# A change to a kernel

A Trainium2 kernel in raw Bass for eight cores. Each change is traced through the code before it is run; then its result is given, and at the end why.

## The inputs

From the reference program:

~~~python
kernel_name = 'mk_decoder_preln_d1_seqx_r8_8889a7'
~~~

The reference program's inputs, by name, type and shape, before any split over the cores:

~~~text
x: float32 [8, 256, 256]
ctx_2048: float32 [8, 1601, 256]
L0_attn_Wq: float32 [256, 2048]
L0_attn_Wk: float32 [256, 512]
L0_attn_Wv: float32 [256, 512]
L0_attn_Wo: float32 [2048, 256]
L0_xattn_q_w: float32 [256, 256]
L0_xattn_q_b: float32 [256]
L0_xattn_k_w: float32 [256, 256]
L0_xattn_k_b: float32 [256]
L0_xattn_v_w: float32 [256, 256]
L0_xattn_v_b: float32 [256]
L0_xattn_k_img_w: float32 [256, 256]
L0_xattn_k_img_b: float32 [256]
L0_xattn_v_img_w: float32 [256, 256]
L0_xattn_v_img_b: float32 [256]
L0_xattn_o_w: float32 [256, 256]
L0_xattn_o_b: float32 [256]
L0_xattn_norm_q_w: float32 [256]
L0_xattn_norm_k_w: float32 [256]
L0_xattn_norm_k_img_w: float32 [256]
L0_ffn_Wr: float32 [256, 8]
L0_ffn_Wg: float32 [8, 256, 256]
L0_ffn_Wu: float32 [8, 256, 256]
L0_ffn_Wd: float32 [8, 256, 256]
~~~

## The kernel

This version passes the check below. Parts that the changes do not touch are left out, as marked.

~~~python
import concourse.bass as bass
from concourse import mybir
from contextlib import ExitStack
F32 = mybir.dt.float32
BF16 = mybir.dt.bfloat16
F32R = mybir.dt.float32r
I32 = mybir.dt.int32
ALU = mybir.AluOpType
ACT = mybir.ActivationFunctionType
X_AXIS = mybir.AxisListType.X
P = 128
CORES, S, D = 8, 256, 256
NT = S // P
FT = D // P
LN_EPS, RMS_EPS = 1e-5, 1e-6
HQ, HKV, HD, WIN = 16, 4, 128, 64
NBLK = S // WIN
NSTEP = NBLK * 2
P_RING = 4
NH, XD = 16, 16
N_TXT, N_IMG = 1344, 257
NKEY = N_TXT + N_IMG
KT_TILES = -(-NKEY // P)
LAST = NKEY - (KT_TILES - 1) * P
MIX = N_TXT // P
HALF = N_TXT - MIX * P
NG = 4
HH = NH // 2
PHASES = [(0, 0), (1, 0), (0, 1), (1, 1)]
NPH = len(PHASES)
XSTEP = NPH * KT_TILES
PARTS = [(0, 0), (1, 0), (2, 0), (0, 1), (1, 1), (0, 2), (1, 2)]
QSLOT = [(0, 3), (3, 5), (5, 7)]
NPART = len(PARTS)
KROWS = XD * NPART
XROWS = KROWS + 2
MAXN = N_TXT // 3
MAX_CHUNKS = [(0, MAXN), (MAXN, MAXN), (2 * MAXN, MAXN), (N_TXT, N_IMG)]
NCHK = len(MAX_CHUNKS)
NO_SCORE = -3e38
XP_RING = 3
KW_RING = 3
CHUNKS = [(0, 2), (2, 4), (4, 6), (6, 8), (8, 10), (10, 11), (11, 13)]
NCH = len(CHUNKS)
NORM_BATCHES = [(0, 6), (6, 13)]
VW = XD + 1
E, F = 8, 256
W_RING = 4
W_RAW = 2
NEWTON = 3
def kinds_of(t):
    return [(0, 0, P)] if t < MIX else [(0, 0, HALF), (1, HALF, P)] if t == MIX else [(1, 0, key_count(t))]
def chunk_of(t):
    return next((j, t - t0) for j, (t0, t1) in enumerate(CHUNKS) if t0 <= t < t1)
def v_slots(t):
    return (t,) if t < MIX else (MIX, MIX + 1) if t == MIX else (t + 1,)
def key_count(t):
    return LAST if t == KT_TILES - 1 else P
def chunk_keys(j):
    return CHUNKS[j][0] * P, min(CHUNKS[j][1] * P, NKEY)
def key_kinds(j):
    k0, k1 = chunk_keys(j)
    return [(w, max(k0, a), min(k1, b)) for w, a, b in ((0, 0, N_TXT), (1, N_TXT, NKEY)) if max(k0, a) < min(k1, b)]
COPIED = [(0, 2, 3, 5, 6), (3,), (3,), (3,)]
COPIES = [(ph, h) for ph in range(NPH) for h in COPIED[ph]]
def maxima(ph):
    out, behind = [], []
    for h in range(HH):
        units = [("mx", ph, h, c) for c in range(NCHK)]
        out += units[:2] + behind + units[2:]
        behind = [("hm", ph, h)] if h in COPIED[ph] else []
    return out + behind
FRONT = [(("ak", 0), 0), (("ak", 1), 1), (("aq", 0), 1), (("aq", 1), 1), (("ak", 2), 1), (("ak", 3), 2), (("vt", 0), 1), (("vt", 1), 0),
         (("aq", 2), 1), (("aq", 3), 2), (("aq", 4), 1), (("kind",), 0), (("aq", 5), 1), (("aq", 6), 0), (("aq", 7), 0)]
class Context:
    def __init__(self):
        self.made, self.squared = 0, 0
        self.after = [(6, g) for g in ([("kr", 0)], [], [("sc", 0)], [("kt", 0), ("sc", 1), ("ks", 0)],
                                       [("kp", 0), ("kt", 1), ("sc", 2), ("ks", 1)], [("kp", 1), ("kt", 2), ("ks", 2)])]
        self.after += [(13, g) for g in ([("kr", 1), ("kp", 2)], [], [("sc", 3)], [("kt", 3), ("sc", 4)],
                                         [("ks", 3), ("kt", 4), ("sc", 5)], [("ks", 4), ("kt", 5), ("kp", 3), ("sc", 6)],
                                         [("ks", 5), ("kt", 6), ("kp", 4)], [("ks", 6), ("kp", 5)],
                                         [("kp", 6), ("krow",)] + [("kd", g) for g in range(NG)])]
    def product(self):
        t = self.made
        self.made += 1
        j, i = chunk_of(t)
        last = t + 1 == CHUNKS[j][1]
        return [("kv", t)] + self.squares(t) + ([("ct", j + 2)] if last and j + 2 < NCH else [])
    def squares(self, until):
        out = [("sq", t) for t in range(self.squared, until)]
        self.squared = until
        return out
    def next(self):
        if not self.after or self.after[0][0] > self.made:
            return []
        need, group = self.after.pop(0)
        return (self.squares(need) if self.squared < need else []) + group
def schedule():
    context = Context()
    ev = [("ln",), ("ct", 0)] + context.product() + [("xt",), ("ct", 1)]
    for e, keys in FRONT:
        for _ in range(keys):
            ev += context.product()
        ev += [e] + context.next()
    early = maxima(0)
    def some(n):
        return [early.pop(0) for _ in range(min(n, len(early)))]
    behind = {3: [("o", 0, 0), ("o", 0, 1)], 4: [("o", 0, 2), ("o", 0, 3), ("x1", 0)], 5: [("xa", 0), ("xT", 0)], 6: [("q", 0), ("qsq", 0)],
# ... lines 110 to 120 left out
    ev += [("o", 1, 0), ("o", 1, 1), ("v", NSTEP - 1), ("qx", 0, 0), ("qx", 0, 1)]
    ev += [("o", 1, 2), ("qx", 0, 2), ("qx", 0, 3)] + some(8) + [("o", 1, 3)] + some(4) + [("x1", 1)]
    ev += some(5) + [("xa", 1)] + some(2) + [("xT", 1)] + some(2) + [("q", 1), ("qsq", 1)]
    ev += some(len(early)) + [("mred", 0), ("mpost", 0), ("qr", 1), ("wd", 0), ("wd", 1), ("wrd",), ("xb", 0), ("xb", 1)]
    mid = {s: [] for s in range(XSTEP)}
    end = {s: [] for s in range(XSTEP + 1)}
    for ph in range(1, NPH):
        s0, s1 = max(0, KT_TILES * (ph - 1) - 3), KT_TILES * ph - 3
        units = maxima(ph)
        for i, e in enumerate(units):
            at, part = divmod(i * (s1 - s0) * 3 // len(units), 3)
            (mid if part == 0 else end)[s0 + at].append(e)
        end[s1 - 1] += [("mred", ph)]
        end[s1] += [("mpost", ph)]
    for at, steps in ((2, [("qx", 1, 0), ("qx", 1, 1)]), (4, [("qx", 1, 2), ("qx", 1, 3)])):
        end[at] += steps
    for ph in range(NPH - 1):
        mid[KT_TILES * (ph + 1) + 2] += [("otr", ph)]
    for at, steps in ((30, [("atr", 0)]), (32, [("oproj", 0)]), (33, [("ln3", 0)]), (35, [("cT", 0)])):
        end[at] += steps
    for e, at in ((0, 14), (1, 24), (2, 32), (3, 40)):
        end[at] += [("ws", e), ("wd", e + W_RAW)]
    end[45] += [("wr",)]
# ... lines 144 to 147 left out
        if s and s % KT_TILES == 0:
            ev += [("oev", s // KT_TILES - 1)]
        ev += end[s]
    ev += [("pv", XSTEP - 1), ("oev", NPH - 1), ("otr", NPH - 1), ("atr", 1), ("oproj", 1), ("ln3", 1), ("cT", 1)]
    for e in range(E + 1):
        if e < E:
            ev += [("gu", e)]
# ... lines 155 to 163 left out
                ev += [("wd", e - 1 + W_RING + W_RAW)]
    return ev
SCHEDULE = schedule()
MISC1 = dict.fromkeys(("ct", "kv", "kt", "xT", "q", "qx", "mx", "mpost"), (6, 7))
MISC3 = dict.fromkeys(("mx", "mpost", "xT", "q", "qx", "otr", "atr", "oproj", "cT"), (4, 5, 7))
BANKS = [MISC1 | dict.fromkeys(("xt", "ak", "aq", "vt", "v"), (4, 5)) | {"s": (0, 1), "t": (2, 3)},
         MISC1 | {"v": (4,), "o": (5,), "s": (0, 1), "t": (2, 3), "mx": (0, 1, 2, 3)},
         MISC3 | {"st": (0, 2), "gu": (0, 2), "router": (7,), "dn": (4, 5)}]
O_BANK = 6
def bank_uses():
    used, turn, place, stretch, before = [0] * 8, {}, {}, 0, None
# ... lines 175 to 187 left out
PLACE, USED_BEFORE = bank_uses()
def decoder_layer(nc, a, out):
    ctx = ExitStack()
    with ctx:
        def sb(name, shape, dt=F32, stack=ctx):
            return stack.enter_context(nc.sbuf_tensor(name, shape, dt))
        def sem(name):
            return ctx.enter_context(nc.semaphore(name))
        X = sb("X", [P, NT, D])
        ident = sb("ident", [P, P])
# ... lines 198 to 209 left out
        Vc = sb("Vc", [P, KT_TILES + 1, NH, VW])
        ks01_made = sb("ks01_made", [P, 4 * NKEY])
        ks23_wq = sb("ks23_wq", [P, 4 * NKEY])
        KS = [m[:, :].bitcast(BF16).rearrange("p (g h n) -> p g h n", g=2, h=4) for m in (ks01_made, ks23_wq)]
        QS = sb("QS", [P, NG, 4, S], BF16)
# ... lines 215 to 220 left out
        qparts = sb("qparts", [P, NT, NH, NPART, XD], BF16)
        sumsq_q = sb("sumsq_q", [P, NT])
        q_rstd = sb("q_rstd", [P, NT])
        xmax = sb("xmax", [P, NPH, HH, NCHK])
        mtop = sb("mtop", [P, 2, HH])
        mneg = sb("mneg", [P, 2 * HH])
        mT = sb("mT", [2 * HH, P], BF16)
        junk = sb("junk", [P, D])
        with ExitStack() as sa:
            XT = sb("XT", [P, FT, S], stack=sa)
# ... lines 231 to 237 left out
            XN = made[:, at[5]:at[5] + NT * D].rearrange("p (t n) -> p t n", t=NT)
# ... lines 239 to 243 left out
            VT = wv_vt[:, FT * HKV * HD:].rearrange("p (h n) -> p h n", h=HKV)
            kw = wv_vt[:, 0:KW_RING * FT * 2 * P].rearrange("p (r f n) -> p r f n", r=KW_RING, f=FT)
            wo = sb("wo", [P, HQ, D], stack=sa)
            QT = sb("QT", [P, NBLK, HQ, WIN], stack=sa)
            KT = sb("KT", [P, HKV, S], stack=sa)
            V = sb("V", [P, 3, HKV * HD], stack=sa)
            PA = sb("PA", [P, P_RING, 512], stack=sa)
            PT = sb("PT", [P, 2, 512], stack=sa)
            OT = sb("OT", [P, HQ, S], stack=sa)
# ... lines 253 to 263 left out
        with ExitStack() as sc:
            attnT = sb("attnT", [P, FT, S], stack=sc)
            XN3 = sb("XN3", [P, NT, D], stack=sc)
# ... lines 267 to 270 left out
            PX = sb("PX", [P, XP_RING, 2, 512], stack=sc)
            Osb = sb("Osb", [P, 2, S], stack=sc)
            copied = sb("copied", [P, 2, NCHK - 1, MAXN], BF16, stack=sc)
            attn = sb("attn", [P, NT, D], stack=sc)
            oinv = sb("oinv", [P, 2, 2, 4], stack=sc)
            otmp = sb("otmp", [P, 2, 2, 64], stack=sc)
# ... lines 277 to 289 left out
        psum = ctx.enter_context(nc.psum_tensor("psum", [P, 8, 512], F32))
# ... lines 291 to 312 left out
        copied_part, copied_max = sem("copied_part"), sem("copied_max")
        mneg_ready, m_rows = sem("mneg_ready"), sem("m_rows")
        pv_done, o_evac, attn_part = sem("pv_done"), sem("o_evac"), sem("attn_part")
# ... lines 316 to 318 left out
        c_xn, c_xhi, c_shift, c_exp = sem("c_xn"), sem("c_xhi"), sem("c_shift"), sem("c_exp")
# ... lines 320 to 322 left out
        def wait_full(eng, *e):
            b, n = PLACE[e]
            eng.wait_ge(bank_full[b], n + 1)
        def wait_read(eng, *e):
            b, n = PLACE[e]
            eng.wait_ge(bank_free[b], n + 1)
        def wait_all_read(eng, steps):
            last = {}
            for e in steps:
                b, n = PLACE[e]
                last[b] = max(last.get(b, 0), n + 1)
            for b, n in sorted(last.items()):
                eng.wait_ge(bank_free[b], n)
        def link_on(eng, semaphore):
            count = [0]
            def link(ins):
                count[0] += 1
                ins.then_inc(semaphore, 1)
                eng.wait_ge(semaphore, count[0])
            return link
        @block.sync
        def _(sp):
            def load_heads(w, n, h0, h1, done):
                sp.dma_start(w[:, :, h0 * HD:h1 * HD],
                             a[n][:, h0 * HD:h1 * HD].rearrange("(f p) n -> p f n", p=P)).then_inc(done, 16)
            def wt(name):
                return a[name].rearrange("(f p) n -> p f n", p=P)
            c_ = a["ctx"]
            def load_text(t0, t1, done):
                sp.dma_start(ctxk[:, t0:t1, :], c_[N_IMG + t0 * P:N_IMG + t1 * P, :].rearrange("(t p) d -> p t d", p=P)).then_inc(done, 16)
# ... lines 353 to 355 left out
            def load_kv(i, s):
                sp.dma_start(xkv_w[i][:, :, 0:D], wt(f"wT_k{s}")).then_inc(load_xkv[i], 16)
                sp.dma_start(xkv_w[i][:, :, D:2 * D], wt(f"wT_v{s}")).then_inc(load_xkv[i], 16)
                sp.dma_start(xkv_b[i][:, 0:D], a[f"L0_xattn_k{s}_b"].partition_broadcast(P)).then_inc(load_xkv[i], 16)
                sp.dma_start(xkv_b[i][:, D:2 * D], a[f"L0_xattn_v{s}_b"].partition_broadcast(P)).then_inc(load_xkv[i], 16)
# ... lines 361 to 386 left out
            for e in SCHEDULE:
                kind_, arg = e[0], e[1:]
                if kind_ == "krow":
                    sp.wait_ge(kind_cast, 1)
                    wait_all_read(sp, [("kv", t) for t in range(KT_TILES)])
                    wait_all_read(sp, [("ak", k) for k in range(2)])
                    sp.wait_ge(k_split, NCH)
                    for half in range(2):
                        sp.dma_start(KS[half][KROWS:XROWS, :, :, :].rearrange("p g h n -> p (g h) n"),
                                     kind.unsqueeze(1).to_broadcast([2, NH // 2, NKEY])).then_inc(kind_rows, 16)
                elif kind_ == "kd":
                    g = arg[0]
                    half, r = divmod(g, 2)
                    for i, (pk, _) in enumerate(PARTS):
                        sp.dma_start(KS[half][XD * i:XD * (i + 1), r, :, :], kp[64 * r:64 * r + 64, pk, half, :]).then_inc(ks_loaded[g], 16)
                elif kind_ == "mpost":
                    wait_read(sp, *e)
                    half, qt = PHASES[arg[0]]
                    sp.dma_start(QS[KROWS:XROWS, 2 * half:2 * half + 2, :, qt * P:(qt + 1) * P].rearrange("p g h n -> p (g h) n"),
                                 mT[:, :]).then_inc(m_rows, 16)
                elif kind_ == "wrd":
                    sp.dma_start(wr[:, :, :], a["L0_ffn_Wr"].rearrange("(f p) n -> p f n", p=P)).then_inc(load_r, 16)
                    sp.dma_start(tri[:, :, :], a["c_tri"]).then_inc(load_r, 16)
# ... lines 410 to 423 left out
        def _(pe):
            def product(dst, stationary, moving, first, last):
                for k, (s_, m_) in enumerate(((0, 0), (0, 1), (1, 0))):
                    mm = pe.matmul(dst, stationary(s_), moving(m_), start=first and k == 0, stop=last and k == 2)
                return mm
            def project(dst, w, head):
                for f in range(FT):
                    mm = pe.matmul(dst, w[:, f, head * HD:(head + 1) * HD], XT[:, f, :], start=(f == 0), stop=(f == FT - 1))
                return mm
            pe.wait_ge(load_ident, 16)
            OBv = bank[O_BANK].rearrange("p (k q) -> p k q", k=2)
            for e in SCHEDULE:
# ... lines 436 to 561 left out
                                       identb[:, :], start=True, stop=True)
                    mm.then_inc(done, 1)
                elif kind_ == "mx":
                    ph, h, c = arg
                    half, qt = PHASES[ph]
                    g = 2 * half + h // 4
                    if (h % 4, c) == (0, 0):
                        pe.wait_ge(ks_loaded[g], 16 * NPART)
                        wait_read(pe, "qx", qt, g)
                    k0, kn = MAX_CHUNKS[c]
                    pe.matmul(dst[:, 0:kn], QS[0:KROWS, g, h % 4, qt * P:(qt + 1) * P], KS[half][0:KROWS, h // 4, h % 4, k0:k0 + kn],
                              start=True, stop=True).then_inc(done, 1)
                elif kind_ == "mpost":
                    pe.wait_ge(mneg_ready, arg[0] + 1)
                    pe.transpose(dst[0:2 * HH, 0:P], mneg[:, :], ident[:, :]).then_inc(done, 1)
                elif kind_ == "st":
                    s = arg[0]
                    ph, t = divmod(s, KT_TILES)
                    half, qt = PHASES[ph]
                    kn = key_count(t)
                    if s < 2:
                        pe.wait_ge(bank_free[b + 1], USED_BEFORE[b + 1])
                    if s == 0:
                        pe.wait_ge(kind_rows, 32)
                    if t == 0:
                        pe.wait_ge(m_rows, 16 * (ph + 1))
                    for h in range(HH):
                        mm = pe.matmul(psum[0:kn, b + h // 4, (h % 4) * P:(h % 4 + 1) * P], KS[half][0:XROWS, h // 4, h % 4, t * P:t * P + kn],
                                       QS[0:XROWS, 2 * half + h // 4, h % 4, qt * P:(qt + 1) * P], start=True, stop=True)
                    mm.then_inc(done, 1)
                elif kind_ == "pv":
                    s = arg[0]
                    ph, t = divmod(s, KT_TILES)
                    half = PHASES[ph][0]
                    kn = key_count(t)
                    if s == 0:
                        pe.wait_ge(bank_free[O_BANK], USED_BEFORE[O_BANK])
                        wait_all_read(pe, [("kv", k) for k in range(KT_TILES)])
                    if t == 0 and ph:
                        pe.wait_ge(o_evac, ph)
                    wait_read(pe, "st", s)
                    for v in v_slots(t):
                        for h in range(HH):
                            gg, r = divmod(h, 4)
                            mm = pe.matmul(OBv[32 * r:32 * r + VW, v // (MIX + 1), gg * P:(gg + 1) * P], Vc[0:kn, v, HH * half + h, :],
                                           PX[0:kn, s % XP_RING, gg, r * P:(r + 1) * P],
                                           start=(v == 0 and gg == 0), stop=(v == KT_TILES and gg == 1), skip_group_check=True,
                                           tile_position=(0, 32 * r))
                    mm.then_inc(pv_done, 1)
                elif kind_ == "otr":
                    pe.wait_ge(o_evac, arg[0] + 1)
                    for kd in range(2):
                        for gg in range(2):
                            o = (2 * kd + gg) * P
                            mm = pe.transpose(dst[:, o:o + P], Osb[:, kd, gg * P:(gg + 1) * P], ident[:, :])
                    mm.then_inc(done, 1)
                elif kind_ == "atr":
                    u = arg[0]
                    pe.wait_ge(attn_part, 2 * (u + 1))
                    for f in range(FT):
                        mm = pe.transpose(dst[:, f * P:(f + 1) * P], attn[:, u, f * P:(f + 1) * P], ident[:, :])
                    mm.then_inc(done, 1)
                elif kind_ == "oproj":
                    u = arg[0]
                    pe.wait_ge(load_xo, 32)
                    wait_read(pe, "atr", u)
                    for f in range(FT):
                        mm = pe.matmul(dst[:, 0:D], attnT[:, f, u * P:(u + 1) * P], xo_w[:, f, :], start=(f == 0), stop=(f == FT - 1))
                    mm.then_inc(done, 1)
                elif kind_ == "cT":
                    u = arg[0]
                    pe.wait_ge(c_xn, u + 1)
                    for f in range(FT):
                        mm = pe.transpose(dst[:, f * P:(f + 1) * P], XN3[:, u, f * P:(f + 1) * P], ident[:, :])
                    mm.then_inc(done, 1)
# ... lines 637 to 643 left out
                elif kind_ == "gu":
                    ex = arg[0]
                    if ex == 0:
                        wait_all_read(pe, [("cT", u) for u in range(NT)])
                    pe.wait_ge(w_lo, ex + 1)
                    for j in range(2):
# ... lines 650 to 663 left out
        def _(act):
            act.wait_ge(sums_cleared, 2)
            for e in SCHEDULE:
# ... lines 667 to 727 left out
                elif kind_ == "xT":
                    u = arg[0]
                    wait_full(act, *e)
                    act.activation(xT[:, :, u * P:(u + 1) * P], src[:, 0:D].rearrange("p (f n) -> p f n", f=FT), ACT.Copy).then_inc(done, 1)
                elif kind_ == "qsq":
                    u = arg[0]
                    wait_read(act, "q", u)
                    if u == 0:
                        act.wait_ge(sq_done, KT_TILES)
                    else:
                        act.wait_ge(qsq_done, u)
                    act.activation(junk[:, :], qraw[:, u, :], ACT.Square, accum_out=sumsq_q[:, u:u + 1]).then_inc(qsq_done, 1)
                elif kind_ == "qr":
                    u = arg[0]
                    for i, (s0, s1) in enumerate(QSLOT):
                        act.wait_ge(q_parts, 3 * u + i + 1)
                        act.activation(qparts[:, u, :, s0 + 1:s1, :],
                                       qparts[:, u, :, s0:s0 + 1, :].to_broadcast([P, NH, s1 - s0 - 1, XD]), ACT.Copy).then_inc(q_copied, 1)
                elif kind_ == "qx":
                    u, g = arg
                    wait_full(act, *e)
                    act.activation(QS[0:KROWS, g, :, u * P:(u + 1) * P], src[0:KROWS, :].rearrange("p (h n) -> p h n", h=4),
                                   ACT.Copy).then_inc(done, 1)
                elif kind_ == "mx" and arg[:2] in COPIES and arg[2] < NCHK - 1:
                    i = COPIES.index(arg[:2])
                    wait_full(act, *e)
                    if i >= 2:
                        act.wait_ge(copied_max, i - 1)
                    act.activation(copied[:, i % 2, arg[2], :], src[:, 0:MAXN], ACT.Copy).then_inc(done, 1)
                elif kind_ == "st":
                    s = arg[0]
                    kn = key_count(s % KT_TILES)
                    wait_full(act, *e)
                    if s >= XP_RING:
                        act.wait_ge(pv_done, s - XP_RING + 1)
                    act.activation(PX[0:kn, s % XP_RING, :, :], psum[0:kn, b:b + 2, :], ACT.Exp, scale=float(XD) ** -0.5).then_inc(done, 1)
                elif kind_ == "oev":
                    g = arg[0]
                    act.wait_ge(pv_done, KT_TILES * (g + 1))
                    if g:
                        wait_full(act, "otr", g - 1)
                    act.activation(Osb[:, :, :], bank[O_BANK].rearrange("p (k q) -> p k q", k=2), ACT.Copy).then_inc(o_evac, 1)
                elif kind_ == "atr":
                    wait_full(act, *e)
                    act.activation(attnT[:, :, arg[0] * P:(arg[0] + 1) * P], src[:, 0:D].rearrange("p (f n) -> p f n", f=FT), ACT.Copy).then_inc(done, 1)
                elif kind_ == "wr":
                    act.wait_ge(load_r, 32)
                    act.activation(wrp[:, 0, :, :], wr[:, :, :], ACT.Copy).then_inc(wr_split, 1)
                elif kind_ == "ws" and arg[0] >= W_RING:
                    ex = arg[0]
# ... lines 778 to 797 left out
        def _(dve):
# ... lines 799 to 816 left out
            def layer_norm(tiles, dst):
                t0, t1 = tiles[0], tiles[-1] + 1
                for t in tiles:
                    ins = dve.bn_stats(stats[:, t, :], X[:, t, :])
                link(ins)
                for t in tiles:
                    ins = dve.bn_aggr(meanvar[:, t, :], stats[:, t, :])
                link(ins)
                inverse_root(meanvar[:, t0:t1, 1], 1.0, LN_EPS, len(tiles), rstd[:, t0:t1])
                for t in tiles:
                    ins = dve.tensor_scalar(dst[:, t, :], X[:, t, :], meanvar[:, t, 0:1], rstd[:, t:t + 1], ALU.subtract, ALU.mult)
                return ins
# ... lines 829 to 831 left out
            for e in SCHEDULE:
# ... lines 833 to 915 left out
                elif kind_ == "q":
                    u = arg[0]
                    wait_full(dve, *e)
                    dve.tensor_tensor(qraw[:, u, :], src[:, 0:D], xq_b[:, :], ALU.add).then_inc(done, 1)
                elif kind_ == "qr":
                    u = arg[0]
# ... lines 922 to 933 left out
                    dve.wait_ge(q_parts, 3 * u + 2)
                    dve.tensor_tensor(part[2], res, part[1], ALU.subtract).then_inc(q_parts, 1)
                elif kind_ == "mx":
                    ph, h, c = arg
                    if (ph, h) in COPIES and c < NCHK - 1:
                        continue
                    wait_full(dve, *e)
                    dve.tensor_reduce(xmax[:, ph, h, c:c + 1], src[:, 0:MAX_CHUNKS[c][1]], X_AXIS, ALU.max).then_inc(done, 1)
                elif kind_ == "hm":
                    wait_all_read(dve, [("mx",) + arg + (c,) for c in range(NCHK - 1)])
                    text = copied[:, COPIES.index(arg) % 2, :, :].rearrange("p c n -> p (c n)")
                    dve.tensor_scalar(text, text, NO_SCORE, NO_SCORE, ALU.max, ALU.max, accum_out=xmax[:, arg[0], arg[1], 0:1]).then_inc(copied_max, 1)
                elif kind_ == "mred":
                    ph = arg[0]
                    copies = sum(p <= ph for p, _ in COPIES)
                    dve.wait_ge(copied_max, copies)
                    wait_all_read(dve, [u for u in maxima(ph) if u[0] == "mx"])
                    dve.tensor_reduce(mtop[:, 0, :], xmax[:, ph, :, 0:NCHK - 1], X_AXIS, ALU.max)
                    link(dve.tensor_copy(mtop[:, 1, :], xmax[:, ph, :, NCHK - 1]))
                    dve.tensor_scalar(mneg[:, :], mtop[:, :, :].rearrange("p k h -> p (k h)"), -1.0, None, ALU.mult).then_inc(mneg_ready, 1)
                elif kind_ == "mpost":
                    ph = arg[0]
                    wait_full(dve, *e)
                    if ph:
                        dve.wait_ge(m_rows, 16 * ph)
                    dve.tensor_copy(mT[:, :], src[0:2 * HH, 0:P]).then_inc(done, 1)
                elif kind_ == "otr":
                    half, qt = PHASES[arg[0]]
                    wait_full(dve, *e)
                    ov = src.rearrange("p (k g h d) -> p k g h d", k=2, g=2, h=4)
                    link(dve.reciprocal(oinv[:, :, :, :], ov[:, :, :, :, XD]))
                    for kd in range(2):
                        ins = dve.tensor_tensor(otmp[:, kd, :, :].rearrange("p g (h d) -> p g h d", h=4), ov[:, kd, :, :, 0:XD],
                                                oinv[:, kd, :, :].unsqueeze(3).to_broadcast([P, 2, 4, XD]), ALU.mult)
                    ins.then_inc(done, 1)
                    wait_read(dve, *e)
                    dve.tensor_tensor(attn[:, qt, P * half:P * (half + 1)], otmp[:, 0, :, :].rearrange("p g n -> p (g n)"),
                                      otmp[:, 1, :, :].rearrange("p g n -> p (g n)"), ALU.add).then_inc(attn_part, 1)
                elif kind_ == "oproj":
                    u = arg[0]
                    wait_full(dve, *e)
                    dve.wait_ge(x_biased, u + 1)
                    dve.tensor_tensor(X[:, u, :], X[:, u, :], src[:, 0:D], ALU.add).then_inc(done, 1)
                elif kind_ == "ln3":
                    wait_read(dve, "oproj", arg[0])
                    layer_norm([arg[0]], XN3).then_inc(c_xn, 1)
                elif kind_ == "cT":
                    u = arg[0]
                    dve.wait_ge(c_xhi, u + 1)
                    dve.tensor_tensor(XT3[:, 1, :, u * P:(u + 1) * P], src[:, 0:D].rearrange("p (f n) -> p f n", f=FT),
                                      XT3[:, 0, :, u * P:(u + 1) * P].bitcast(F32), ALU.subtract).then_inc(done, 1)
                elif kind_ == "router":
                    wait_full(dve, *e)
                    lv = src[:, 0:NT * E].rearrange("p (t e) -> p t e", e=E)
                    link(dve.tensor_reduce(top[:, :], lv, X_AXIS, ALU.max))
                    dve.tensor_tensor(logit[:, :, :], lv, top[:, :].unsqueeze(2).to_broadcast([P, NT, E]), ALU.subtract).then_inc(c_shift, 1)
                elif kind_ == "gates":
                    dve.wait_ge(c_exp, 1)
# ... lines 992 to 1027 left out
            def inverse_root(src, scale, eps, y):
                n = y.shape[1]
                v, t = (k[:, 0:n] for k in pool_newton)
                link(pool.tensor_scalar(v, src, scale, eps, ALU.mult, ALU.add))
                link(pool.tensor_tensor(y, v, minus_half[:, 0:n], ALU.pow))
                link(pool.tensor_tensor(t, y, y, ALU.mult))
                link(pool.tensor_tensor(t, t, v, ALU.mult))
                link(pool.tensor_scalar(t, t, -0.5, 1.5, ALU.mult, ALU.add))
                return pool.tensor_tensor(y, y, t, ALU.mult)
# ... lines 1037 to 1083 left out
def kernel(**inputs):
# ... lines 1085 to 1087 left out
    def constants():
        r = _np.arange(P)[:, None] % WIN
        k = _np.arange(P)[None, :]
        own = (k < WIN) & (k <= r)
        std = (k >= r + 1) & (k <= r + WIN)
        swap = ((k < WIN) & (k <= r)) | ((k >= WIN) & (k - WIN >= r + 1))
        mask = _np.stack([_np.where(m, 0.0, -1e30) for m in (own, std, swap)], 1).astype(_np.float32)
        tri = _np.broadcast_to(_np.tril(_np.ones((E, E), _np.float32), -1), (P, E, E))
        kinds = _np.zeros((2, NKEY), _np.float32)
        kinds[0, :N_TXT] = 1.0
        kinds[1, N_TXT:] = 1.0
        return {"c_ident": _np.eye(P, dtype=_np.float32), "c_mask": mask, "c_tri": _np.ascontiguousarray(tri), "c_kind": kinds}
# ... lines 1100 to 1113 left out
    aps = {n[3:]: nc.dram_tensor(n, v.shape, mybir.dt.from_np(v.dtype), kind="ExternalInput").ap() for n, v in in_maps[0].items()}
    out = nc.dram_tensor("out_x", (S, D), F32, kind="ExternalOutput").ap()
# ... lines 1116 to 1119 left out
~~~

## The check

Each version is built for the chip and then run in the instruction-level simulator with its race detector on. The run must end, and the outputs must be finite and agree with the reference within bounds. A version can fail by a data race, a semaphore race, a deadlock, NaN or inf, wrong values, a read of memory that it has not written, or a refusal by the build. The simulator fills memory that was never written with NaN and refuses most reads of bytes that still belong to an earlier tile.

## Change 1, to the kernel above

~~~diff
--- before.py
+++ after.py
@@ -25,9 +25,8 @@
 MIX = N_TXT // P
 HALF = N_TXT - MIX * P
 NG = 4
-HH = NH // 2
-PHASES = [(0, 0), (1, 0), (0, 1), (1, 1)]
-NPH = len(PHASES)
+GH = NH // NG
+NPH = NG
 XSTEP = NPH * KT_TILES
 PARTS = [(0, 0), (1, 0), (2, 0), (0, 1), (1, 1), (0, 2), (1, 2)]
 QSLOT = [(0, 3), (3, 5), (5, 7)]
@@ -61,14 +60,13 @@
 def key_kinds(j):
     k0, k1 = chunk_keys(j)
     return [(w, max(k0, a), min(k1, b)) for w, a, b in ((0, 0, N_TXT), (1, N_TXT, NKEY)) if max(k0, a) < min(k1, b)]
-COPIED = [(0, 2, 3, 5, 6), (3,), (3,), (3,)]
-COPIES = [(ph, h) for ph in range(NPH) for h in COPIED[ph]]
-def maxima(ph):
+COPIED = {(0, 0): (0, 2), (0, 1): (0, 2), (2, 0): (3,), (3, 0): (3,)}
+def maxima(g, u):
     out, behind = [], []
-    for h in range(HH):
-        units = [("mx", ph, h, c) for c in range(NCHK)]
+    for h in range(GH):
+        units = [("mx", g, u, h, c) for c in range(NCHK)]
         out += units[:2] + behind + units[2:]
-        behind = [("hm", ph, h)] if h in COPIED[ph] else []
+        behind = [("hm", g, u, h)] if h in COPIED.get((g, u), ()) else []
     return out + behind
 FRONT = [(("ak", 0), 0), (("ak", 1), 1), (("aq", 0), 1), (("aq", 1), 1), (("ak", 2), 1), (("ak", 3), 2), (("vt", 0), 1), (("vt", 1), 0),
          (("aq", 2), 1), (("aq", 3), 2), (("aq", 4), 1), (("kind",), 0), (("aq", 5), 1), (("aq", 6), 0), (("aq", 7), 0)]
@@ -103,7 +101,7 @@
         for _ in range(keys):
             ev += context.product()
         ev += [e] + context.next()
-    early = maxima(0)
+    early = maxima(0, 0) + maxima(1, 0)
     def some(n):
         return [early.pop(0) for _ in range(min(n, len(early)))]
     behind = {3: [("o", 0, 0), ("o", 0, 1)], 4: [("o", 0, 2), ("o", 0, 3), ("x1", 0)], 5: [("xa", 0), ("xT", 0)], 6: [("q", 0), ("qsq", 0)],
@@ -121,23 +119,21 @@
     ev += [("o", 1, 0), ("o", 1, 1), ("v", NSTEP - 1), ("qx", 0, 0), ("qx", 0, 1)]
     ev += [("o", 1, 2), ("qx", 0, 2), ("qx", 0, 3)] + some(8) + [("o", 1, 3)] + some(4) + [("x1", 1)]
     ev += some(5) + [("xa", 1)] + some(2) + [("xT", 1)] + some(2) + [("q", 1), ("qsq", 1)]
-    ev += some(len(early)) + [("mred", 0), ("mpost", 0), ("qr", 1), ("wd", 0), ("wd", 1), ("wrd",), ("xb", 0), ("xb", 1)]
+    ev += some(6) + [("qr", 1)] + some(4) + [("qx", 1, 0)] + maxima(0, 1)
+    ev += [("mred", 0), ("mpost", 0), ("qx", 1, 1), ("wd", 0), ("wd", 1), ("wrd",), ("xb", 0), ("xb", 1)]
     mid = {s: [] for s in range(XSTEP)}
     end = {s: [] for s in range(XSTEP + 1)}
     for ph in range(1, NPH):
         s0, s1 = max(0, KT_TILES * (ph - 1) - 3), KT_TILES * ph - 3
-        units = maxima(ph)
+        units = early + maxima(1, 1) if ph == 1 else maxima(ph, 0) + maxima(ph, 1)
         for i, e in enumerate(units):
             at, part = divmod(i * (s1 - s0) * 3 // len(units), 3)
             (mid if part == 0 else end)[s0 + at].append(e)
         end[s1 - 1] += [("mred", ph)]
         end[s1] += [("mpost", ph)]
-    for at, steps in ((2, [("qx", 1, 0), ("qx", 1, 1)]), (4, [("qx", 1, 2), ("qx", 1, 3)])):
-        end[at] += steps
+    end[2] += [("qx", 1, 2), ("qx", 1, 3)]
     for ph in range(NPH - 1):
         mid[KT_TILES * (ph + 1) + 2] += [("otr", ph)]
-    for at, steps in ((30, [("atr", 0)]), (32, [("oproj", 0)]), (33, [("ln3", 0)]), (35, [("cT", 0)])):
-        end[at] += steps
     for e, at in ((0, 14), (1, 24), (2, 32), (3, 40)):
         end[at] += [("ws", e), ("wd", e + W_RAW)]
     end[45] += [("wr",)]
@@ -148,7 +144,8 @@
         if s and s % KT_TILES == 0:
             ev += [("oev", s // KT_TILES - 1)]
         ev += end[s]
-    ev += [("pv", XSTEP - 1), ("oev", NPH - 1), ("otr", NPH - 1), ("atr", 1), ("oproj", 1), ("ln3", 1), ("cT", 1)]
+    ev += [("pv", XSTEP - 1), ("oev", NPH - 1), ("otr", NPH - 1), ("atr", 0), ("atr", 1), ("oproj", 0), ("oproj", 1), ("ln3",),
+           ("cT", 0), ("cT", 1)]
     for e in range(E + 1):
         if e < E:
             ev += [("gu", e)]
@@ -164,6 +161,7 @@
                 ev += [("wd", e - 1 + W_RING + W_RAW)]
     return ev
 SCHEDULE = schedule()
+COPIES = [e[1:] for e in SCHEDULE if e[0] == "hm"]
 MISC1 = dict.fromkeys(("ct", "kv", "kt", "xT", "q", "qx", "mx", "mpost"), (6, 7))
 MISC3 = dict.fromkeys(("mx", "mpost", "xT", "q", "qx", "otr", "atr", "oproj", "cT"), (4, 5, 7))
 BANKS = [MISC1 | dict.fromkeys(("xt", "ak", "aq", "vt", "v"), (4, 5)) | {"s": (0, 1), "t": (2, 3)},
@@ -221,10 +219,10 @@
         qparts = sb("qparts", [P, NT, NH, NPART, XD], BF16)
         sumsq_q = sb("sumsq_q", [P, NT])
         q_rstd = sb("q_rstd", [P, NT])
-        xmax = sb("xmax", [P, NPH, HH, NCHK])
-        mtop = sb("mtop", [P, 2, HH])
-        mneg = sb("mneg", [P, 2 * HH])
-        mT = sb("mT", [2 * HH, P], BF16)
+        xmax = sb("xmax", [P, NPH, GH, NT, NCHK])
+        mtop = sb("mtop", [P, 2, GH, NT])
+        mneg = sb("mneg", [P, 2 * GH * NT])
+        mT = sb("mT", [2 * GH * NT, P], BF16)
         junk = sb("junk", [P, D])
         with ExitStack() as sa:
             XT = sb("XT", [P, FT, S], stack=sa)
@@ -401,9 +399,7 @@
                         sp.dma_start(KS[half][XD * i:XD * (i + 1), r, :, :], kp[64 * r:64 * r + 64, pk, half, :]).then_inc(ks_loaded[g], 16)
                 elif kind_ == "mpost":
                     wait_read(sp, *e)
-                    half, qt = PHASES[arg[0]]
-                    sp.dma_start(QS[KROWS:XROWS, 2 * half:2 * half + 2, :, qt * P:(qt + 1) * P].rearrange("p g h n -> p (g h) n"),
-                                 mT[:, :]).then_inc(m_rows, 16)
+                    sp.dma_start(QS[KROWS:XROWS, arg[0], :, :], mT[:, :]).then_inc(m_rows, 16)
                 elif kind_ == "wrd":
                     sp.dma_start(wr[:, :, :], a["L0_ffn_Wr"].rearrange("(f p) n -> p f n", p=P)).then_inc(load_r, 16)
                     sp.dma_start(tri[:, :, :], a["c_tri"]).then_inc(load_r, 16)
@@ -562,62 +558,58 @@
                                        identb[:, :], start=True, stop=True)
                     mm.then_inc(done, 1)
                 elif kind_ == "mx":
-                    ph, h, c = arg
-                    half, qt = PHASES[ph]
-                    g = 2 * half + h // 4
-                    if (h % 4, c) == (0, 0):
+                    g, u, h, c = arg
+                    if (h, c) == (0, 0):
                         pe.wait_ge(ks_loaded[g], 16 * NPART)
-                        wait_read(pe, "qx", qt, g)
+                        wait_read(pe, "qx", u, g)
                     k0, kn = MAX_CHUNKS[c]
-                    pe.matmul(dst[:, 0:kn], QS[0:KROWS, g, h % 4, qt * P:(qt + 1) * P], KS[half][0:KROWS, h // 4, h % 4, k0:k0 + kn],
+                    pe.matmul(dst[:, 0:kn], QS[0:KROWS, g, h, u * P:(u + 1) * P], KS[g // 2][0:KROWS, g % 2, h, k0:k0 + kn],
                               start=True, stop=True).then_inc(done, 1)
                 elif kind_ == "mpost":
                     pe.wait_ge(mneg_ready, arg[0] + 1)
-                    pe.transpose(dst[0:2 * HH, 0:P], mneg[:, :], ident[:, :]).then_inc(done, 1)
+                    pe.transpose(dst[0:2 * GH * NT, 0:P], mneg[:, :], ident[:, :]).then_inc(done, 1)
                 elif kind_ == "st":
                     s = arg[0]
-                    ph, t = divmod(s, KT_TILES)
-                    half, qt = PHASES[ph]
+                    g, t = divmod(s, KT_TILES)
                     kn = key_count(t)
                     if s < 2:
                         pe.wait_ge(bank_free[b + 1], USED_BEFORE[b + 1])
                     if s == 0:
                         pe.wait_ge(kind_rows, 32)
                     if t == 0:
-                        pe.wait_ge(m_rows, 16 * (ph + 1))
-                    for h in range(HH):
-                        mm = pe.matmul(psum[0:kn, b + h // 4, (h % 4) * P:(h % 4 + 1) * P], KS[half][0:XROWS, h // 4, h % 4, t * P:t * P + kn],
-                                       QS[0:XROWS, 2 * half + h // 4, h % 4, qt * P:(qt + 1) * P], start=True, stop=True)
+                        pe.wait_ge(m_rows, 16 * (g + 1))
+                    for h in range(GH):
+                        mm = pe.matmul(psum[0:kn, b + h // 2, (h % 2) * S:(h % 2 + 1) * S], KS[g // 2][0:XROWS, g % 2, h, t * P:t * P + kn],
+                                       QS[0:XROWS, g, h, :], start=True, stop=True)
                     mm.then_inc(done, 1)
                 elif kind_ == "pv":
                     s = arg[0]
-                    ph, t = divmod(s, KT_TILES)
-                    half = PHASES[ph][0]
+                    g, t = divmod(s, KT_TILES)
                     kn = key_count(t)
                     if s == 0:
                         pe.wait_ge(bank_free[O_BANK], USED_BEFORE[O_BANK])
                         wait_all_read(pe, [("kv", k) for k in range(KT_TILES)])
-                    if t == 0 and ph:
-                        pe.wait_ge(o_evac, ph)
+                    if t == 0 and g:
+                        pe.wait_ge(o_evac, g)
                     wait_read(pe, "st", s)
                     for v in v_slots(t):
-                        for h in range(HH):
-                            gg, r = divmod(h, 4)
-                            mm = pe.matmul(OBv[32 * r:32 * r + VW, v // (MIX + 1), gg * P:(gg + 1) * P], Vc[0:kn, v, HH * half + h, :],
-                                           PX[0:kn, s % XP_RING, gg, r * P:(r + 1) * P],
-                                           start=(v == 0 and gg == 0), stop=(v == KT_TILES and gg == 1), skip_group_check=True,
-                                           tile_position=(0, 32 * r))
+                        for h in range(GH):
+                            mm = pe.matmul(OBv[32 * h:32 * h + VW, v // (MIX + 1), :], Vc[0:kn, v, GH * g + h, :],
+                                           PX[0:kn, s % XP_RING, h // 2, (h % 2) * S:(h % 2 + 1) * S],
+                                           start=(v == 0), stop=(v == KT_TILES), skip_group_check=True,
+                                           tile_position=(0, 32 * h))
                     mm.then_inc(pv_done, 1)
                 elif kind_ == "otr":
                     pe.wait_ge(o_evac, arg[0] + 1)
                     for kd in range(2):
-                        for gg in range(2):
-                            o = (2 * kd + gg) * P
-                            mm = pe.transpose(dst[:, o:o + P], Osb[:, kd, gg * P:(gg + 1) * P], ident[:, :])
+                        for u in range(NT):
+                            o = (2 * kd + u) * P
+                            mm = pe.transpose(dst[:, o:o + P], Osb[:, kd, u * P:(u + 1) * P], ident[:, :])
                     mm.then_inc(done, 1)
                 elif kind_ == "atr":
                     u = arg[0]
-                    pe.wait_ge(attn_part, 2 * (u + 1))
+                    if u == 0:
+                        pe.wait_ge(attn_part, NG)
                     for f in range(FT):
                         mm = pe.transpose(dst[:, f * P:(f + 1) * P], attn[:, u, f * P:(f + 1) * P], ident[:, :])
                     mm.then_inc(done, 1)
@@ -630,7 +622,7 @@
                     mm.then_inc(done, 1)
                 elif kind_ == "cT":
                     u = arg[0]
-                    pe.wait_ge(c_xn, u + 1)
+                    pe.wait_ge(c_xn, 1)
                     for f in range(FT):
                         mm = pe.transpose(dst[:, f * P:(f + 1) * P], XN3[:, u, f * P:(f + 1) * P], ident[:, :])
                     mm.then_inc(done, 1)
@@ -748,12 +740,12 @@
                     wait_full(act, *e)
                     act.activation(QS[0:KROWS, g, :, u * P:(u + 1) * P], src[0:KROWS, :].rearrange("p (h n) -> p h n", h=4),
                                    ACT.Copy).then_inc(done, 1)
-                elif kind_ == "mx" and arg[:2] in COPIES and arg[2] < NCHK - 1:
-                    i = COPIES.index(arg[:2])
+                elif kind_ == "mx" and arg[:3] in COPIES and arg[3] < NCHK - 1:
+                    i = COPIES.index(arg[:3])
                     wait_full(act, *e)
                     if i >= 2:
                         act.wait_ge(copied_max, i - 1)
-                    act.activation(copied[:, i % 2, arg[2], :], src[:, 0:MAXN], ACT.Copy).then_inc(done, 1)
+                    act.activation(copied[:, i % 2, arg[3], :], src[:, 0:MAXN], ACT.Copy).then_inc(done, 1)
                 elif kind_ == "st":
                     s = arg[0]
                     kn = key_count(s % KT_TILES)
@@ -934,49 +926,50 @@
                     dve.wait_ge(q_parts, 3 * u + 2)
                     dve.tensor_tensor(part[2], res, part[1], ALU.subtract).then_inc(q_parts, 1)
                 elif kind_ == "mx":
-                    ph, h, c = arg
-                    if (ph, h) in COPIES and c < NCHK - 1:
+                    g, u, h, c = arg
+                    if (g, u, h) in COPIES and c < NCHK - 1:
                         continue
                     wait_full(dve, *e)
-                    dve.tensor_reduce(xmax[:, ph, h, c:c + 1], src[:, 0:MAX_CHUNKS[c][1]], X_AXIS, ALU.max).then_inc(done, 1)
+                    dve.tensor_reduce(xmax[:, g, h, u, c:c + 1], src[:, 0:MAX_CHUNKS[c][1]], X_AXIS, ALU.max).then_inc(done, 1)
                 elif kind_ == "hm":
                     wait_all_read(dve, [("mx",) + arg + (c,) for c in range(NCHK - 1)])
                     text = copied[:, COPIES.index(arg) % 2, :, :].rearrange("p c n -> p (c n)")
-                    dve.tensor_scalar(text, text, NO_SCORE, NO_SCORE, ALU.max, ALU.max, accum_out=xmax[:, arg[0], arg[1], 0:1]).then_inc(copied_max, 1)
+                    dve.tensor_scalar(text, text, NO_SCORE, NO_SCORE, ALU.max, ALU.max, accum_out=xmax[:, arg[0], arg[2], arg[1], 0:1]).then_inc(copied_max, 1)
                 elif kind_ == "mred":
-                    ph = arg[0]
-                    copies = sum(p <= ph for p, _ in COPIES)
-                    dve.wait_ge(copied_max, copies)
-                    wait_all_read(dve, [u for u in maxima(ph) if u[0] == "mx"])
-                    dve.tensor_reduce(mtop[:, 0, :], xmax[:, ph, :, 0:NCHK - 1], X_AXIS, ALU.max)
-                    link(dve.tensor_copy(mtop[:, 1, :], xmax[:, ph, :, NCHK - 1]))
-                    dve.tensor_scalar(mneg[:, :], mtop[:, :, :].rearrange("p k h -> p (k h)"), -1.0, None, ALU.mult).then_inc(mneg_ready, 1)
+                    g = arg[0]
+                    copies = [i + 1 for i, c in enumerate(COPIES) if c[0] == g]
+                    if copies:
+                        dve.wait_ge(copied_max, copies[-1])
+                    wait_all_read(dve, [e for u in range(NT) for e in maxima(g, u) if e[0] == "mx"])
+                    dve.tensor_reduce(mtop[:, 0, :, :], xmax[:, g, :, :, 0:NCHK - 1], X_AXIS, ALU.max)
+                    link(dve.tensor_copy(mtop[:, 1, :, :], xmax[:, g, :, :, NCHK - 1]))
+                    dve.tensor_scalar(mneg[:, :], mtop[:, :, :, :].rearrange("p k h u -> p (k h u)"), -1.0, None, ALU.mult).then_inc(mneg_ready, 1)
                 elif kind_ == "mpost":
                     ph = arg[0]
                     wait_full(dve, *e)
                     if ph:
                         dve.wait_ge(m_rows, 16 * ph)
-                    dve.tensor_copy(mT[:, :], src[0:2 * HH, 0:P]).then_inc(done, 1)
+                    dve.tensor_copy(mT[:, :], src[0:2 * GH * NT, 0:P]).then_inc(done, 1)
                 elif kind_ == "otr":
-                    half, qt = PHASES[arg[0]]
                     wait_full(dve, *e)
-                    ov = src.rearrange("p (k g h d) -> p k g h d", k=2, g=2, h=4)
+                    ov = src.rearrange("p (k u h d) -> p k u h d", k=2, u=NT, h=GH)
                     link(dve.reciprocal(oinv[:, :, :, :], ov[:, :, :, :, XD]))
                     for kd in range(2):
-                        ins = dve.tensor_tensor(otmp[:, kd, :, :].rearrange("p g (h d) -> p g h d", h=4), ov[:, kd, :, :, 0:XD],
-                                                oinv[:, kd, :, :].unsqueeze(3).to_broadcast([P, 2, 4, XD]), ALU.mult)
+                        ins = dve.tensor_tensor(otmp[:, kd, :, :].rearrange("p u (h d) -> p u h d", h=GH), ov[:, kd, :, :, 0:XD],
+                                                oinv[:, kd, :, :].unsqueeze(3).to_broadcast([P, NT, GH, XD]), ALU.mult)
                     ins.then_inc(done, 1)
                     wait_read(dve, *e)
-                    dve.tensor_tensor(attn[:, qt, P * half:P * (half + 1)], otmp[:, 0, :, :].rearrange("p g n -> p (g n)"),
-                                      otmp[:, 1, :, :].rearrange("p g n -> p (g n)"), ALU.add).then_inc(attn_part, 1)
+                    dve.tensor_tensor(attn[:, :, GH * XD * arg[0]:GH * XD * (arg[0] + 1)], otmp[:, 0, :, :], otmp[:, 1, :, :],
+                                      ALU.add).then_inc(attn_part, 1)
                 elif kind_ == "oproj":
                     u = arg[0]
                     wait_full(dve, *e)
                     dve.wait_ge(x_biased, u + 1)
                     dve.tensor_tensor(X[:, u, :], X[:, u, :], src[:, 0:D], ALU.add).then_inc(done, 1)
                 elif kind_ == "ln3":
-                    wait_read(dve, "oproj", arg[0])
-                    layer_norm([arg[0]], XN3).then_inc(c_xn, 1)
+                    for u in range(NT):
+                        wait_read(dve, "oproj", u)
+                    layer_norm([0, 1], XN3).then_inc(c_xn, 1)
                 elif kind_ == "cT":
                     u = arg[0]
                     dve.wait_ge(c_xhi, u + 1)
~~~

### Trace

1. Hunks in order.
 - Constants: `HH`, `PHASES` go; `GH = 4`, `NPH = NG = 4`; `XSTEP` stays 4 x 13 = 52.
 - `COPIED`, `maxima(g, u)`: keys gain a query tile; `hm` keys become (g, u, h).
 - `schedule`: `early`, `qr 1`, `qx 1 *`, `mred`/`mpost` 0 and the phase-1 units move; `atr 0`, `oproj 0`, `ln3`, `cT 0` go to the tail.
 - `COPIES` comes from `SCHEDULE`.
 - `xmax` and `mtop` are reshaped; `mneg` and `mT` keep their sizes, written with `GH` and `NT`.
 - SP: the `mpost` DMA into QS rows 112:114.
 - PE: `mx`, `mpost`, `st` (two banks), `pv` (bank 6), `otr`, `atr`, `cT`.
 - ACT: `mx` copies into `copied`.
 - DVE: `mx`, `hm`, `mred`, `mpost`, `otr`, `ln3`; semaphores `copied_max`, `attn_part`, `c_xn`.

2. Sizes. `xmax` had 4x8x4 = 128 floats and has 4x4x2x4 = 128. `mtop` has 16, `mneg` 16, `mT` [16,128]. No allocation grows, so the overlay of stack `sc` on `sa` keeps its addresses.

3. Event order for the maxima. `maxima(0,0)` gives 16 `mx` plus 2 `hm` = 18, and `maxima(1,0)` gives 16, so `early` has 34. The printed calls take 8+4+5+2+2+6+4 = 31. The first 18 are out before `maxima(0, 1)`. What remains, at most 3, goes into `early + maxima(1, 1)`. Could a unit be lost? No: that concatenation carries every leftover. Part of `schedule` is left out, and the count of pops there is not needed for this.

4. Does each `mx` find its QS columns? The PE does `wait_read(pe, "qx", u, g)` at (h, c) = (0, 0). (0,0) and (1,0) use `qx 0 0` and `qx 0 1`, listed before `some(8)`. (0,1) uses `qx 1 0`, listed just before it and after `qr 1`. (1,1) uses `qx 1 1`, listed before the `st` steps. (2,1) and (3,1) use `qx 1 2`/`qx 1 3` at `end[2]`, while phase 2 units start at s0 = 10. Every producer precedes its waiter, so no cycle appears here.

5. The `copied` ring. Schedule order of `hm` is (0,0,0), (0,0,2), (0,1,0), (0,1,2), (2,0,3), (3,0,3): indices 0 to 5. ACT at i = 2 waits `copied_max` >= 1, which is `hm` 0 freeing slot 0; at i = 3 it waits 2, and at i = 5 it waits 4, `hm` 3 freeing slot 1. Does the first write into the overlay come sooner than before? The first copy is still unit 0 and the slot-1 copy is still unit 9 of `early`, so neither moves.

6. `mred`. For g = 0 `copies` is [1,2,3,4], wait 4; g = 1 has none; g = 2 waits 5; g = 3 waits 6. `hm` writes `xmax[:, arg[0], arg[2], arg[1], 0:1]` = [g, h, u, 0], agreeing with the plain `mx` write `xmax[:, g, h, u, c:c + 1]`. For copied heads, entries c = 1, 2 are read without a printed write. The old code read the same kind of entries, so their initial fill lies in an unprinted line that the diff leaves alone. Its exact indexing cannot be seen; the printed lines show no fault.

7. Row order of the shifts. `mneg` flattens (k h u), so `mT` row is 8k + 2h + u. The destination `QS[KROWS:XROWS, arg[0], :, :]` runs k, h, 256 columns, and column u*128 + n is the half from row u. For k=1, h=2, u=1: source row 13, flat 13*128 = 1664; destination 1024 + 512 + 128 = 1664. Both sides hold 2048 elements. The shapes are [2,4,256] against [16,128], with last dims 256 and 128, where formerly both were 128. Would the builder refuse it? Unequal shapes were already accepted: [2,8,128] against [16,128], and `kd` uses [16,4,1601] against [64,1601]. The unequal last dim is new and the Trainium skill does not say how the builder splits it. No printed line shows a refusal; it stays a residual risk.

8. Reuse of `mT` and `mneg`. DVE at `mpost` g waits `m_rows` >= 16g before rewriting `mT`. `mred` g+1 comes after DVE's `wait_full` on `mpost` g, so the PE has read `mneg`. SP issues each DMA after `wait_read(sp, *e)`. Counts are 16, 32, 48, 64, with one DMA in flight at a time.

9. `st`. Output `psum[0:kn, b + h // 2, (h % 2) * S:...]`: h = 0..3 gives (b,0), (b,256), (b+1,0), (b+1,256), each 256 fp32 within one bank. The second start in a bank clears bits but not data, and neither half accumulates later. QS columns of u = 1 for group g were awaited by the PE at `mx` (g,1,0,0), and rows 112:114 by `m_rows` 16(g+1). For s = 0 and 1 the second bank waits `USED_BEFORE[b + 1]`. `bank_uses` is left out in part; its table is keyed by event kinds that still exist.

10. `pv`. PX is copied bank for bank, so head h sits at (h // 2, (h % 2)*256), the place read. Output is `OBv[32 * h:32 * h + VW, v // (MIX + 1), :]`, 256 columns. Is `start=(v == 0)` for every h a clash? Per the Trainium skill's PSUM page the flag clears the bank on the quadrants written only; each h is its own quadrant and has exactly one matmul per v. At v = 0 the quadrant clears. v = 10 adds into columns 0:256. v = 11 is the first into 256:512, with bits clear, so it overwrites. v = 13 is last. The old `gg == 0` guard was needed for two outputs per quadrant; now there is one, so dropping it is sound. The next group starts after `o_evac` >= g. Vc head 4g + h matches QS [g, h].

11. `otr`. Osb [P,2,256] is transposed at o = 0, 128, 256, 384 as (kd, u). `ov` splits 512 as 2x2x4x32, with the sum at d = 16. `oinv` [P,2,2,4] and each `otmp[:, kd, :, :]` [P,2,64] fit as (k, u, h) and (u, h d). The result goes to `attn[:, :, 64g:64g+64]`, columns 64g + 16h + d, the head order of the old layout. Two SBUF operands both start at partition 0. `oev` g waits for `otr` g-1 before Osb is rewritten.

12. Tail. `attn_part` rises once per group to 4; `atr 0` waits `NG` = 4 and follows `otr 3`, and `atr 1` comes behind it on the PE. Old `atr 0` at `end[30]` would have read half-filled columns, hence the move. Each `oproj` waits for its `atr`. `ln3` waits for both `oproj` reads and then runs tiles [0, 1]; the last `tensor_scalar` increments `c_xn` to 1. VectorE is strict FIFO in the skill's queue description, and the same last-instruction idiom is used through `link` inside `layer_norm`. PE `cT` waits 1 for u = 0 and u = 1. A leftover `u + 1` would have hung; it is replaced. The DVE's `inverse_root` is left out, with length passed as 2; `rstd[:, 0:2]` fits NT = 2.

13. Memory lifetimes. `attn`, `attnT` and `XN3` are now written or read later, and all sit in `sc`. KS[0] is last read in group 1, earlier than before, and `qparts` is finished at `end[2]` instead of `end[4]`. Weight loads at 14, 24, 32, 40 meet no longer-lived neighbour in the printed lines.

14. Weighing. No certain fault was found. The riskiest new access is the one-piece `mT` DMA into QS rows, closed for ordering by `pe.wait_ge(m_rows, 16 * (g + 1))` and for layout by step 7. Next is the per-head start flag in bank 6, closed by one quadrant per head. The residue is the DMA's unequal last dim and the unprinted fill of `xmax`. The forecast is a pass.

Verdict before the run: it passes the check (chance of passing: 82 in 100).

### Result

The version passed the check. It also gave the right result on a Trainium2 chip.

## Why change 1 passed

A near version deadlocked:

~~~text
DeadlockException: Deadlock detected!
simulate(): machine quiescent with 21 timeline(s) still parked — deadlock:
  core 0 I-124: parked on SemWait { wait: SyncWait { sync_type: semaphore, id: 115, ant_name: Some("bank_free7"), wait_mode: sem_ge_imm, wait_value: Some(18), wait_reg: None }, receive_overhead_ns: 0 }
  core 0 I-2100: parked on SemWait { wait: SyncWait { sync_type: semaphore, id: 165, ant_name: Some("copied_max"), wait_mode: sem_ge_imm, wait_value: Some(4), wait_reg: None }, receive_overhead_ns: 8 }
[cut]
~~~

From that version to this one:

~~~diff
--- before.py
+++ after.py
@@ -61,5 +61,5 @@
     k0, k1 = chunk_keys(j)
     return [(w, max(k0, a), min(k1, b)) for w, a, b in ((0, 0, N_TXT), (1, N_TXT, NKEY)) if max(k0, a) < min(k1, b)]
-COPIED = {(0, 0): (0, 2), (1, 0): (0, 2), (0, 1): (0, 2), (2, 0): (3,), (3, 0): (3,)}
+COPIED = {(0, 0): (0, 2), (0, 1): (0, 2), (2, 0): (3,), (3, 0): (3,)}
 def maxima(g, u):
     out, behind = [], []
~~~

The easiest place to break is the `copied` ring. `COPIES` numbers heads by the order of their `hm` events, while ACT copies in `mx` order and waits `copied_max` >= `i - 1`. The two orders must agree. The printed `some` calls take 31 units of `early`, whose first 18 are `maxima(0, 0)`, so the cut falls inside `maxima(1, 0)`; `maxima(0, 1)` is then inserted whole. The line that keeps this right is `COPIED = {(0, 0): (0, 2), (0, 1): (0, 2), (2, 0): (3,), (3, 0): (3,)}`: group (1, 0) has no copied head, so no copy can be parted from its `hm`.

The near version adds `(1, 0): (0, 2)`. By the printed pops, 13 of that group's 18 units come out, including the four `mx` of (1, 0, 2). Its `hm` is left behind `maxima(0, 1)`, so `COPIES` begins (0,0,0), (0,0,2), (1,0,0), (0,1,0), (0,1,2), (1,0,2). Head (1,0,2) gets i = 5 and ACT waits for 4, the value in the message. The fourth increment is the `hm` of (0,1,0), whose copies stand later in ACT's own order. The message does not name the engine of the `bank_free7` wait, and the printed lines do not settle which one it is. The rule comes from the code, and the message agrees.

The trace in hindsight. The forecast was right. Steps 3 and 5 come nearest: step 3 puts `maxima(0, 0)` wholly before `maxima(0, 1)` and the leftover in (1, 0), and step 5 lists the six `hm` and their waits. Neither says that ACT's copy order must equal the `hm` order, nor that a cut inside a copying group would break it; step 14 ranked the `mT` DMA and the start flag instead. The run settles step 7's doubt on last dims 256 against 128, and for this run step 6's unprinted fill of `xmax`. Steps 3, 6, 9 and 12 leaned on left-out lines of `schedule`, the fill, `bank_uses` and `inverse_root`.

To carry over. When a ring's slot numbers come from the order of consumer events and a schedule splits or interleaves the lists, check that the producing engine meets the entries in that same order, above all where a cut falls between a copy and its consumer.
